# A change to a kernel

A Trainium2 kernel in raw Bass. Each change is traced through the code before it is run; then its result is given, and at the end why.

## The inputs

From the reference program:

~~~python
kernel_name = 'mk_audio_tower_d2_tok_audfeat256_r4_16f496'
~~~

The reference program's inputs, by name, type and shape:

~~~text
x: float32 [64, 375, 16]
L0_tok_W: float32 [64, 256]
L0_tok_b: float32 [64]
L0_tok_gamma: float32 [64]
L0_tok_beta: float32 [64]
L0_attn_Wq: float32 [64, 64]
L0_attn_bq: float32 [64]
L0_attn_Wk: float32 [64, 64]
L0_attn_bk: float32 [64]
L0_attn_Wv: float32 [64, 64]
L0_attn_bv: float32 [64]
L0_attn_Wl: float32 [64, 64]
L0_attn_bl: float32 [64]
L0_attn_gamma: float32 [64]
L0_attn_beta: float32 [64]
L0_ffn_router_w: float32 [32, 64]
L0_ffn_router_b: float32 [32]
L0_ffn_W1: float32 [32, 64, 16]
L0_ffn_b1: float32 [32, 16]
L0_ffn_W2: float32 [32, 16, 64]
L0_ffn_b2: float32 [32, 64]
L1_attn_kw1: float32 [64, 64]
L1_attn_kb1: float32 [64]
L1_attn_kw2: float32 [32, 64]
L1_attn_kb2: float32 [32]
L1_attn_qw1: float32 [64, 64]
L1_attn_qb1: float32 [64]
L1_attn_qw2: float32 [32, 64]
L1_attn_qb2: float32 [32]
L1_attn_vw: float32 [64, 64]
L1_attn_vb: float32 [64]
L1_ffn_sW1: float32 [64, 64]
L1_ffn_sb1: float32 [64]
L1_ffn_sW2: float32 [64, 128]
L1_ffn_sb2: float32 [128]
L1_ffn_sW3: float32 [128, 64]
L1_ffn_sb3: float32 [64]
L1_ffn_eW1: float32 [4, 64, 128]
L1_ffn_eb1: float32 [4, 128]
L1_ffn_eW2: float32 [4, 128, 64]
L1_ffn_eb2: float32 [4, 64]
L1_ffn_eW3: float32 [4, 64, 64]
L1_ffn_eb3: float32 [4, 64]
L1_ffn_gW: float32 [64, 4]
L1_ffn_gb: float32 [4]
~~~

## The kernel

This version passes the check below. Parts that the changes do not touch are left out, as marked.

~~~python
from contextlib import ExitStack
import numpy as np
import concourse.bass as bass
from concourse import mybir
B, SEQ, FEAT = 64, 375, 16
PATCH, STRIDE, D = 16, 8, 64
TOK = (SEQ - PATCH) // STRIDE + 1
BLOCKS = TOK + PATCH // STRIDE - 1
P = 128
HALVES = P // D
HB = B // HALVES
CHUNKS = 4
CB = HB // CHUNKS
CW = CB * TOK
PADW = CW + D - TOK
CJ = CB // 2
TT = 60
NT = CW // (2 * TT)
NE, NH = 32, 16
MT = NE * NH // P
KP = 32
SH1, SH2, EH1, EH2, EX = 64, 128, 128, 64, 4
BANKS = 8
BIG = 2.0 ** 100
EPS = 1e-5
PI = float(np.float32(np.pi))
F32 = mybir.dt.float32
F32R = mybir.dt.float32r
BF16 = mybir.dt.bfloat16
ALU = mybir.AluOpType
ACT = mybir.ActivationFunctionType
LN_EXP = "natural_log_exp_and_others"
AX = mybir.AxisListType
PACK = [
    ("tokW", P), ("center", P), ("tokb", 1), ("tokg", 1), ("tokbeta", 1),
    ("mean", P), ("Wq", P), ("Wk", P), ("Wv", P), ("Wl", P), ("bq", 1), ("bk", 1), ("bv", 1), ("bl", 1),
    ("bng", 1), ("bnb", 1), ("avg", P), ("ident", P),
    ("router", HALVES * NE), ("routerb", HALVES * NE), ("rank", HALVES * NE),
    ("W1", MT * P), ("M1", MT * P), ("W2", MT * D), ("B2", HALVES * P),
    ("kw1", P), ("qw1", P), ("kw2", P), ("qw2", P), ("vw", P), ("vb", CB * D), ("causal", TOK),
    ("kb1", 1), ("qb1", 1), ("kb2", 1), ("qb2", 1), ("fold", 1), ("sbias", 1),
    ("gW", HALVES * EX), ("gb", HALVES * EX), ("grank", HALVES * EX),
    ("sW1", P), ("sW2", HALVES * P), ("sW3", D), ("eW1", EX * P), ("eW2", EX * D),
    ("eW3", 2 * D), ("eB3", P), ("gsel", HALVES * 2 * P),
    ("sb1", 1), ("sb2", 1), ("sb3", 1), ("eb1", EX), ("eb2", 2),
]
COL, WIDTH = {}, dict(PACK)
_at = 0
for _n, _w in PACK:
    COL[_n] = _at
    _at += _w
PACKW = _at
CUT1 = COL["mean"]
CUT2 = COL["router"]
HID_ACT, HID_DVE = (0, 1, 3, 5, 6), (2, 4, 7)
GT_AT, GATES_IN = 3, ((), (0, 1), (2,), (3,))
E1_ACT = ((0, 1, 3, 4, 5, 7), (0, 2, 4, 6), (0, 2, 4, 6), (0, 2, 4, 6))
RELU_ACT = 2
LG_BEHIND, LG_AT = 3, 1
BN_AFTER = 1
OH_AT = 4
AHEAD = 2
def live(c):
    return 0 <= c < CHUNKS
def psum_plan():
    plan, uses, drains, release, count = {}, [0] * BANKS, [0] * BANKS, [0] * BANKS, 0
    readers = {"k": 2}
    def fill(tile, hold=8):
        nonlocal count
        b = release.index(min(release))
        after = drains[b] + readers.get(tile[0], 1)
        plan[tile] = (b, uses[b], drains[b], after)
        uses[b] += 1
        drains[b] = after
        release[b] = count + hold
        count += 1
    fill("setup", 1)
    for s in range(CHUNKS + 9):
        for tile, behind, hold in (("tok", 0, 12), ("var0", 1, 4), ("cen1", 2, 12), ("var1", 3, 4), ("q", 4, 4),
                                   ("k", 4, 5), ("s", 5, 7), ("v", 5, 5), ("pta", 7, 5), ("ptb", 7, 5),
                                   ("pv", 8, 5), ("wl", 9, 5)):
            if live(s - behind):
                fill((tile, s - behind), hold)
    for c in range(CHUNKS):
        if c == BN_AFTER:
            fill("bn1", 4)
        fill(("cen2", c), 12)
    for s in range(CHUNKS + 4):
        for tile, behind, hold in (("lg", LG_BEHIND, 7), ("var2", 1, 3)):
            if live(s - behind) and (tile, s - behind) != ("lg", CHUNKS - 1):
                fill((tile, s - behind), hold)
    for c in range(CHUNKS + 6):
        if live(c):
            for i in range(HALVES * MT):
                if c == 0 and i == 0:
                    fill(("oh", 0, 0), 4), fill(("oh", 0, 1), 4)
                fill(("hid", c, i))
                if c == 0 and i == max(LG_AT, AHEAD - 1):
                    fill(("lg", CHUNKS - 1), 7)
                if i == OH_AT and live(c + 1):
                    fill(("oh", c + 1, 0), 6), fill(("oh", c + 1, 1), 6)
        if live(c - 1):
            fill(("moe", c - 1), 6)
        if live(c - 2):
            fill(("cen3", c - 2), 16)
        if live(c - 3):
            fill(("var3", c - 3), 4)
        if live(c - 6):
            fill(("q1", c - 6), 6)
        if live(c - 5):
            fill(("k1", c - 5), 6)
        if c == 7:
            fill(("v3", 0), 5)
    for c in range(CHUNKS):
        fill(("k2", c)), fill(("q2", c))
    for c in range(1, CHUNKS):
        fill(("v3", c), 5)
    for s in range(CHUNKS + 4):
        for tile, behind, hold in (("st", 0, 4), ("ret", 1, 4), ("cen4", 2, 9), ("var4", 3, 3), ("s1", 4, 4)):
            if tile == "s1" and s == 4:
                fill("gate", 12)
            if live(s - behind):
                fill((tile, s - behind), hold)
    for c in range(CHUNKS):
        fill(("s2a", c)), fill(("s2b", c))
    for c in range(CHUNKS + 1):
        if live(c):
            for i in range(HALVES * EX):
                fill(("e1", c, i))
                if i == GT_AT:
                    for g in GATES_IN[c]:
                        fill(("gt", g), 8)
        if c:
            for i in (0, 2):
                fill(("e2", c - 1, i)), fill(("e2", c - 1, i + 1)), fill(("g", c - 1, i)), fill(("g", c - 1, i + 1))
            fill(("fin", c - 1))
    return plan
def audio_tower_kernel(nc, xblk, wpack, out):
    plan = psum_plan()
    each = range(CHUNKS)
    with ExitStack() as ctx:
        def sb(name, *free, dt=F32):
            return ctx.enter_context(nc.sbuf_tensor(name, [P, *free], dt))
        def sem(name):
            return ctx.enter_context(nc.semaphore(name))
        bank = [ctx.enter_context(nc.psum_tensor(f"bank{i}", [P, 512], F32)) for i in range(BANKS)]
        filled = [sem(f"filled{i}") for i in range(BANKS)]
        drained = [sem(f"drained{i}") for i in range(BANKS)]
        GT = CHUNKS * NT * HALVES
        W = sb("W", PACKW)
        X = sb("X", CHUNKS, HALVES, CB, BLOCKS)
        tokW = sb("tokW_centred", 2 * D + 1)
        eps = sb("eps", 1)
        sq = sb("sq", CHUNKS, CW)
        lnv = sb("lnv", CHUNKS, CW)
        rstd = sb("rstd", CHUNKS, CW)
        z = sb("z", CHUNKS, CW)
        h0 = sb("h0", CHUNKS, CW)
        x1 = sb("x1", CHUNKS, PADW)
        q = sb("q", CHUNKS, PADW)
        diag = sb("diag", CHUNKS, CB, HALVES, TOK)
        v = sb("v", CHUNKS, CJ, HALVES, D)
        mx = sb("mx", CHUNKS, CB)
        e = sb("e", CHUNKS, PADW)
        rsum = sb("rsum", CHUNKS, CB)
        rinv = sb("rinv", CHUNKS, CB)
        pT = sb("pT", CHUNKS, CB, 2, TOK)
        stats = sb("stats", CHUNKS, 6)
        bn = sb("bn", 12)
        h01 = sb("h01", CHUNKS, CW)
        x2 = sb("x2", CHUNKS, PADW)
        lmx = sb("lmx", CHUNKS, NT * HALVES)
        first = sb("first", CHUNKS, NT * HALVES, NE)
        onehot = sb("onehot", 2, NT, HALVES, 2, NE, dt=BF16)
        xs = sb("xs", 2, HALVES, CHUNKS, CW, dt=F32R)
        ident_b = sb("ident_b", P, dt=BF16)
        ident_r = sb("ident_r", P, dt=F32R)
        w1s = sb("w1s", 2, MT, P, dt=F32R)
        e1s = sb("e1s", 2, EX, P, dt=F32R)
        center_r = sb("center_r", P, dt=F32R)
        b2s = sb("b2s", HALVES, P, dt=F32R)
        b3s = sb("b3s", P, dt=F32R)
        gsel = sb("gsel", 4, P, dt=F32R)
        hid = sb("hid", 2, HALVES * MT, CW)
        gl = sb("gl", GT, EX)
        ga = sb("ga", GT, EX)
# ... lines 187 to 205 left out
        def w(name, lo=0, n=None, rows=slice(0, P)):
            n = WIDTH[name] if n is None else n
            return W[rows, COL[name] + lo:COL[name] + lo + n]
# ... lines 209 to 211 left out
        CONSTANTS = 9
# ... lines 213 to 229 left out
        def ps(tile, rows=slice(0, P), n=CW):
            return bank[plan[tile][0]][rows, 0:n]
        def claim(pe, tile):
            b, use, before, _ = plan[tile]
            if use:
                pe.wait_ge(drained[b], before)
        def full(tile):
            return filled[plan[tile][0]]
        def arrived(eng, tile):
            b, use, _, _ = plan[tile]
            eng.wait_ge(filled[b], use + 1)
        def free(tile):
            return drained[plan[tile][0]]
        def evacuated(eng, tile):
            b, _, _, after = plan[tile]
            eng.wait_ge(drained[b], after)
        def y_wait(eng, c):
            eng.wait_ge(*((y_ready, c + 1) if c < RELU_ACT else (y2_ready, c - RELU_ACT + 1)))
# ... lines 248 to 250 left out
        def _(sp):
# ... lines 252 to 256 left out
            for r in range(2):
                for c in each:
                    n = CHUNKS * r + c
                    if r:
                        arrived(sp, ("hid", c, HALVES * MT - 1))
                    for part, src, ready, count in ((0, xh, xh_ready, n + 1), (1, xl, xl_ready[c], r + 1)):
                        sp.wait_ge(ready, count)
# ... lines 264 to 273 left out
        def _(pe):
            mm = nc.tensor.matmul
            def centre(i, src, c):
                t = (f"cen{i}", c)
                claim(pe, t)
                mm(ps(t), w("center"), src[:, c, 0:CW], start=True, stop=True).then_inc(full(t), 1)
            def centre_parts(i, c):
                t = (f"cen{i}", c)
                pe.wait_ge(weights_split, SPLITS)
                pe.wait_ge(hlo_ready, c + 1)
                claim(pe, t)
                mm(ps(t), center_r[:, :], hh[:, c, :], start=True, stop=False)
                mm(ps(t), center_r[:, :], hlo[:, c, :], start=False, stop=True).then_inc(full(t), 1)
            def variance(i, c):
                pe.wait_ge(sq_ready[i], c + 1)
                t = (f"var{i}", c)
                claim(pe, t)
                mm(ps(t), w("mean"), sq[:, c, :], start=True, stop=True).then_inc(full(t), 1)
            def values(t, x, weight):
                claim(pe, t)
                c = t[1]
                for b in range(CB):
                    j, s = b // 2, b % 2
                    last = mm(bank[plan[t][0]][half[s], j * P:j * P + P], x[:, c, b * TOK:b * TOK + D],
                              w(weight), start=True, stop=True)
                last.then_inc(full(t), 1)
            def products(t, stationary, diagonal):
                claim(pe, t)
                c = t[1]
                for b in range(CB):
                    j, s = b // 2, b % 2
                    last = mm(bank[plan[t][0]][half[s], 2 * j * TOK:2 * (j + 1) * TOK],
                              stationary[:, c, b * TOK:b * TOK + D], diagonal[:, c, b, :, :], start=True, stop=True)
                last.then_inc(full(t), 1)
            def weighted_values(t, pairs):
                claim(pe, t)
                c = t[1]
                for j in range(CJ):
                    for h in range(HALVES):
                        last = mm(bank[plan[t][0]][half[h], 2 * j * TOK:2 * (j + 1) * TOK],
                                  v[:, c, j, h, :], pairs[:, c, HALVES * j + h, :, :], start=True, stop=True)
                last.then_inc(full(t), 1)
# ... lines 316 to 379 left out
            def router_logits(c):
                t = ("lg", c)
                pe.wait_ge(w_loaded[2], 16)
                evacuated(pe, ("cen2", c))
                claim(pe, t)
                for i in range(2 * NT):
                    u, r = i // 2, i % 2
                    last = mm(bank[plan[t][0]][half[r], u * HALVES * NE:(u + 1) * HALVES * NE],
                              x2[:, c, i * TT:i * TT + D], w("router"), start=True, stop=True)
                last.then_inc(full(t), 1)
            for s in range(CHUNKS + 4):
                if live(s):
                    y_wait(pe, s)
                    mm(ps(("cen2", s)), w("center"), hl[:, s, 0:CW], start=False, stop=True).then_inc(full(("cen2", s)), 1)
                if 0 <= s - LG_BEHIND < CHUNKS - 1:
                    router_logits(s - LG_BEHIND)
                if live(s - 1):
                    variance(2, s - 1)
            def one_hot_rows(c):
                pe.wait_ge(oh_ready, c + 1)
                for h in range(HALVES):
                    t = ("oh", c, h)
                    claim(pe, t)
                    for u in range(NT):
                        last = mm(bank[plan[t][0]][half[1], 2 * u * TT:2 * (u + 1) * TT],
                                  onehot[:, c % 2, u, h].rearrange("p i e -> p (i e)"),
                                  ident_b[:, :].rearrange("p (s t) -> p s t", s=2)[:, :, 0:TT], start=True, stop=True)
                    last.then_inc(full(t), 1)
            def hidden(c, i):
                t = ("hid", c, i)
                claim(pe, t)
                mm(ps(t), w1s[:, 0, i % MT, :], xs[:, 0, i // MT, c, :], start=True, stop=False)
            def hidden_own(c, i):
                t = ("hid", c, i)
                mm(ps(t), w1s[:, 1, i % MT, :], xs[:, 1, i // MT, c, :], start=False, stop=True).then_inc(full(t), 1)
            for c in range(CHUNKS + 6):
                if live(c):
# ... lines 417 to 422 left out
                    for h in range(HALVES):
                        evacuated(pe, ("oh", c, h))
                    for i in range(HALVES * MT):
                        if i >= AHEAD:
                            hidden(c, i)
                        hidden_own(c, i)
                        if c == 0 and i == LG_AT:
                            router_logits(CHUNKS - 1)
                        if i == OH_AT and live(c + 1):
                            one_hot_rows(c + 1)
                if live(c - 1):
                    t = ("moe", c - 1)
                    claim(pe, t)
                    for h in range(HALVES):
                        mm(ps(t), b2s[:, h, :], xs[:, 1, h, c - 1, :], start=(h == 0), stop=False)
                    for m in range(MT):
                        for h in range(HALVES):
                            evacuated(pe, ("hid", c - 1, h * MT + m))
                            last = mm(ps(t, half[h]), w("W2", m * D, D), hid[:, (c - 1) % 2, h * MT + m, :],
                               start=False, stop=(m == MT - 1))
                    last.then_inc(full(t), 1)
                if live(c - 2):
# ... lines 445 to 516 left out
                                              ident_r[:, :].rearrange("p (s t) -> p s t", s=2)[:, :, 0:TT],
                                              start=True, stop=True)
                                last.then_inc(full(t), 1)
                if c:
                    evacuated(pe, ("gt", c - 1))
                    for h in range(HALVES):
                        for pair in range(2):
                            i = 2 * h + pair
                            t = ("e2", c - 1, i)
                            claim(pe, t)
                            for j in range(2):
                                x = 2 * pair + j
                                evacuated(pe, ("e1", c - 1, h * EX + x))
                                last = mm(ps(t, half[j]), w("eW2", x * D, D), hid[:, (c - 1) % 2, h * EX + x, :],
                                          start=True, stop=True)
                            last.then_inc(full(t), 1)
                        for pair in range(2):
                            i = 2 * h + pair
                            t = ("g", c - 1, i)
                            claim(pe, t)
                            mm(ps(t), gsel[:, i, :], gT[:, c - 1, :], start=True, stop=True).then_inc(full(t), 1)
                    t = ("fin", c - 1)
                    claim(pe, t)
                    mm(ps(t), b3s[:, :], gT[:, c - 1, :], start=True, stop=False)
                    for h, n in enumerate(("s2a", "s2b")):
                        evacuated(pe, (n, c - 1))
                        mm(ps(t, half[h]), w("sW3"), s2[h][:, c - 1, :], start=False, stop=False)
                    for pair in range(2):
                        for h in range(HALVES):
                            evacuated(pe, ("g", c - 1, 2 * h + pair))
                            last = mm(ps(t, half[h]), w("eW3", pair * D, D), ge[:, (c - 1) % 2, 2 * h + pair, :],
                                      start=False, stop=(pair == 1))
                    last.then_inc(full(t), 1)
        @block.scalar
        def _(act):
            f = nc.scalar.activation
            def square(i, tile, c, bias=0.0):
                arrived(act, (tile, c))
                f(sq[:, c, :], ps((tile, c)), ACT.Square, bias=bias).then_inc(sq_ready[i], 1)
            def log_variance(i, c):
                t = (f"var{i}", c)
                arrived(act, t)
                f(lnv[:, c, :], ps(t), ACT.Ln, bias=eps[:, 0:1]).then_inc(free(t), 1)
            def deviation(i, c):
                evacuated(act, (f"var{i}", c))
                f(rstd[:, c, :], lnv[:, c, :], ACT.Exp, scale=-0.5).then_inc(rstd_ready[i], 1)
            def split_hi(x, tile, c):
                evacuated(act, (tile, c))
                f(xh[:, c, :], x[:, c, 0:CW], ACT.Copy).then_inc(xh_ready, 1)
            act.dma_start(X[:, 0], xblk[:, 0]).then_inc(x_loaded[0], 16)
            act.preload_act_table_set(LN_EXP)
            act.wait_ge(constants, 1)
            evacuated(act, "setup")
            for s in range(CHUNKS + 9):
                if live(s):
                    square(0, "tok", s, tokW[:, 2 * D:2 * D + 1])
                if live(s - 1):
                    log_variance(0, s - 1)
                if live(s - 1):
                    deviation(0, s - 1)
                if live(s - 2):
                    square(1, "cen1", s - 2)
                if live(s - 3):
                    log_variance(1, s - 3)
                if live(s - 3):
                    deviation(1, s - 3)
                if live(s - 4):
                    c = s - 4
                    act.wait_ge(w_loaded[1], 16)
                    arrived(act, ("q", c))
                    f(q[:, c, 0:CW], ps(("q", c)), ACT.Identity, bias=w("bq")).then_inc(free(("q", c)), 1)
                    act.wait_ge(constants, CONSTANTS)
                    arrived(act, ("k", c))
                    f(diag[half[1], c, :, 1, :], ps(("k", c), half[1]).rearrange("p (b t) -> p b t", t=TOK),
                      ACT.Identity, bias=w("bk", rows=half[1])).then_inc(free(("k", c)), 1)
                if live(s - 5):
                    c = s - 5
                    evacuated(act, ("s", c))
                    f(e[:, c, 0:CW], e[:, c, 0:CW], ACT.Exp, scale=1.0 / D).then_inc(e_ready, 1)
                    arrived(act, ("v", c))
                    f(v[:, c].rearrange("p j h d -> p (j h d)"), ps(("v", c), n=CB * D), ACT.Copy)\
                        .then_inc(free(("v", c)), 1)
                if live(s - 7):
                    c = s - 7
                    arrived(act, ("pta", c))
                    for r in range(2):
                        rows = slice(D * r, D * r + TOK)
                        last = f(pT[rows, c, 0:4, r, :],
                                 bank[plan[("pta", c)][0]][rows, :].rearrange("p (g s n) -> p g s n", s=2, n=D)[:, :, r, 0:TOK],
                                 ACT.Copy)
                    last.then_inc(free(("pta", c)), 1)
                if live(s - 9):
                    c = s - 9
                    act.wait_ge(stats_ready, c + 1)
                    f(hl[:, c, 0:CW], ps(("wl", c)), ACT.Identity, bias=w("bl")).then_inc(free(("wl", c)), 1)
            act.wait_ge(bn_step, 4)
            f(bn[:, 5:6], bank[plan["bn1"][0]][:, 1:2], ACT.Ln, bias=bn[:, 4:5]).then_inc(free("bn1"), 1)
            evacuated(act, "bn1")
            f(bn[:, 6:7], bn[:, 5:6], ACT.Exp, scale=-0.5).then_inc(bn_rstd, 1)
            act.wait_ge(bn_step, 6)
            for c in range(RELU_ACT):
                f(hl[:, c, 0:CW], hl[:, c, 0:CW], ACT.Relu, bias=bn[:, 8:9], scale=bn[:, 7:8]).then_inc(y_ready, 1)
            def route_rows(c):
                for h in range(HALVES):
                    t = ("oh", c, h)
                    arrived(act, t)
                    f(xs[half[1], 1, h, c, :], ps(t, half[1]), ACT.Copy).then_inc(free(t), 1)
            for s in range(CHUNKS + 2):
                if live(s):
                    square(2, "cen2", s)
                if live(s - 1):
                    log_variance(2, s - 1)
                if s == CHUNKS + 1:
                    route_rows(0)
                if live(s - 2):
                    split_hi(x2, "cen2", s - 2)
                if live(s - 1):
                    deviation(2, s - 1)
            for c in range(CHUNKS + 4):
                if 0 <= c - 2 < CHUNKS - 1:
                    evacuated(act, ("moe", c - 2))
                    f(hh[:, c - 2, :], h2[:, c - 2, :], ACT.Copy).then_inc(hh_ready, 1)
                if live(c):
                    if c >= 2:
                        arrived(act, ("moe", c - 2))
                    for i in HID_ACT:
                        t = ("hid", c, i)
                        arrived(act, t)
                        f(hid[:, c % 2, i, :], ps(t), ACT.Relu).then_inc(free(t), 1)
                        if i == OH_AT - 1 and live(c + 1):
                            route_rows(c + 1)
                if live(c - 2):
                    square(3, "cen3", c - 2)
                if live(c - 3):
                    log_variance(3, c - 3)
                    deviation(3, c - 3)
            act.preload_act_table(ACT.Tanh)
            for c in each:
                for n, dst in (("k1", k1), ("q1", q1)):
                    arrived(act, (n, c))
                    f(dst[:, c, 0:CW], ps((n, c)), ACT.Tanh, bias=w(n[0] + "b1")).then_inc(free((n, c)), 1)
            for c in each:
                for n, dst in (("k2", kf), ("q2", qf)):
                    arrived(act, (n, c))
                    f(dst[:, c, 0:CW], ps((n, c)), ACT.Tanh, bias=w(n[0] + "b2")).then_inc(free((n, c)), 1)
            act.preload_act_table(ACT.Sin)
            for c in each:
                act.wait_ge(k_folded, c + 1)
                f(kf[:, c, 0:CW], kf[:, c, 0:CW], ACT.Sin, bias=w("sbias"), scale=PI).then_inc(kf_ready, 1)
                act.wait_ge(q_folded, c + 1)
                for h in range(HALVES):
                    last = f(diag[half[h], c, :, h, :], qf[half[h], c, 0:CW].rearrange("p (b t) -> p b t", t=TOK),
                             ACT.Sin, bias=w("sbias", rows=half[h]), scale=PI)
                last.then_inc(qf_ready, 1)
            act.preload_act_table_set(LN_EXP)
            for s in range(2, CHUNKS + 4):
                if live(s - 2):
                    square(4, "cen4", s - 2)
                if live(s - 3):
                    log_variance(4, s - 3)
                    deviation(4, s - 3)
                if live(s - 4):
                    c = s - 4
                    split_hi(x4, "cen4", c)
                    arrived(act, ("s1", c))
                    f(s1[:, c, :], ps(("s1", c)), ACT.Relu, bias=w("sb1")).then_inc(free(("s1", c)), 1)
            act.wait_ge(gate_step, 2)
            f(ga[:, :, :], gl[:, :, :], ACT.Exp).then_inc(gate_exp, 1)
            for c in each:
                for h, n in enumerate(("s2a", "s2b")):
                    arrived(act, (n, c))
                    f(s2[h][:, c, :], ps((n, c)), ACT.Relu, bias=w("sb2")).then_inc(free((n, c)), 1)
            act.wait_ge(gate_step, 17)
            f(gs[:, 5, :], gs[:, 4, :], ACT.Exp).then_inc(gate_exp, 1)
            for c in range(CHUNKS + 1):
                if c < CHUNKS:
                    if c >= 2:
                        arrived(act, ("e2", c - 2, 3))
                    for i in E1_ACT[c]:
                        t = ("e1", c, i)
                        arrived(act, t)
                        f(hid[:, c % 2, i, :], ps(t), ACT.Relu, bias=w("eb1", i % EX, 1)).then_inc(free(t), 1)
                        if i == 4 and c == 1:
                            t = ("gt", 0)
                            arrived(act, t)
                            f(gT[:, 0, :], ps(t), ACT.Copy).then_inc(free(t), 1)
                if c:
                    for i in range(4):
                        t = ("e2", c - 1, i)
                        arrived(act, t)
                        if c >= 3:
                            evacuated(act, ("g", c - 3, i))
                        f(e2[:, (c - 1) % 2, i, :], ps(t), ACT.Relu, bias=w("eb2", i % 2, 1)).then_inc(free(t), 1)
        @block.gpsimd
        def _(pool):
            pool.memset(eps[:, :], EPS).then_inc(constants, 1)
            for t in (x1, q, e, x2):
                pool.memset(t[:, :, CW:PADW], 0.0).then_inc(constants, 1)
            pool.memset(twice[:, :, :, :, TOK:D].rearrange("p c g i m -> p (c g i) m"), 0.0).then_inc(constants, 1)
            for t in (diag, pT):
                pool.memset(t[:, :, :, :, :], 0.0).then_inc(constants, 1)
            pool.memset(gp[:, :, :, :].bitcast(F32), 0.0).then_inc(constants, 1)
            for c in each:
                pool.wait_ge(h0_ready, c + 1)
                evacuated(pool, ("cen1", c))
                pool.tensor_tensor(h01[:, c, :], h0[:, c, :], x1[:, c, 0:CW], ALU.add).then_inc(h01_ready, 1)
            for c in each:
                pool.wait_ge(inv_ready, c + 1)
                pool.tensor_tensor(twice[:, c, :, 1, 0:TOK], e[:, c, 0:CW].rearrange("p (g m) -> p g m", m=TOK),
                                   rinv[:, c, :].rearrange("p (g o) -> p g o", o=1).broadcast_to([P, CB, TOK]),
                                   ALU.mult).then_inc(p_ready[1], 1)
            pool.wait_ge(w_loaded[1], 16)
            pool.tensor_copy(ident_b[:, :], w("ident")).then_inc(weights_split, 1)
            pool.wait_ge(w_loaded[2], 16)
            n = 1
            def split_lo(x, c, count):
                pool.wait_ge(xh_ready, count)
                pool.tensor_tensor(xl[:, c, :], x[:, c, 0:CW], xh[:, c, :], ALU.subtract).then_inc(xl_ready[c], 1)
            for name, dst in (("W1", w1s[:, 0].rearrange("p m k -> p (m k)")),
                              ("M1", w1s[:, 1].rearrange("p m k -> p (m k)")),
                              ("B2", b2s[:, :, :].rearrange("p h m -> p (h m)")),
                              ("ident", ident_r), ("center", center_r), ("gsel", gsel), ("eW1", e1s), ("eB3", b3s[:, :])):
                if name == "ident":
                    assert n == SPLITS1
                    for c in each:
                        split_lo(x2, c, c + 1)
                src = w(name)
                if name in ("ident", "center", "gsel"):
                    flat = dst[:, :] if name != "gsel" else dst[:, :, :].rearrange("p i m -> p (i m)")
                    pool.tensor_copy(flat, src).then_inc(weights_split, 1)
                    n += 1
                elif name in ("W1", "M1", "B2", "eB3"):
                    pool.tensor_copy(dst, src).then_inc(weights_split, 1)
                    n += 1
                    for rows in {"W1": (), "M1": (half[0], slice(D + NE, P)), "B2": (slice(D + NE, P),), "eB3": (half[1],)}[name]:
                        pool.wait_ge(weights_split, n)
                        pool.tensor_tensor(dst[rows], w(name, rows=rows), dst[rows], ALU.subtract)\
                            .then_inc(weights_split, 1)
                        n += 1
                else:
                    hi, lo = (dst[:, i].rearrange("p x m -> p (x m)") for i in range(2))
                    pool.tensor_copy(hi, src).then_inc(weights_split, 1)
                    n += 1
                    pool.wait_ge(weights_split, n)
                    pool.tensor_tensor(lo, src, hi, ALU.subtract).then_inc(weights_split, 1)
                    n += 1
                pool.wait_ge(weights_split, n)
            assert n == SPLITS
            for c in range(CHUNKS - 1):
                pool.wait_ge(hh_ready, c + 1)
                pool.tensor_tensor(hlo[:, c, :], h2[:, c, :], hh[:, c, :], ALU.subtract).then_inc(hlo_ready, 1)
# ... lines 768 to 770 left out
        def _(dve):
            tt, ts, stt = nc.vector.tensor_tensor, nc.vector.tensor_scalar, nc.vector.scalar_tensor_tensor
            def across(column, n):
                return column.rearrange("p (g o) -> p g o", o=1).broadcast_to([column.shape[0], column.shape[1], n])
            def normalise(i, dst, c):
                dve.wait_ge(rstd_ready[i], c + 1)
                t = (f"cen{i}", c)
                tt(dst[:, c, 0:CW], ps(t), rstd[:, c, :], ALU.mult).then_inc(free(t), 1)
# ... lines 779 to 794 left out
                    dve.wait_ge(w_loaded[1], 16)
                    dve.wait_ge(constants, CONSTANTS)
                    arrived(dve, ("k", c))
                    ts(diag[half[0], c, :, 0, :], ps(("k", c), half[0]).rearrange("p (b t) -> p b t", t=TOK),
                       w("bk", rows=half[0]), None, ALU.add).then_inc(free(("k", c)), 1)
                if live(s - 5):
                    c = s - 5
                    arrived(dve, ("s", c))
                    scores = ps(("s", c)).rearrange("p (b m) -> p b m", b=CB)
                    nc.vector.reduce_max(mx[:, c, :], scores, AX.X).then_inc(max_ready, 1)
                    dve.wait_ge(max_ready, c + 1)
                    tt(e[:, c, 0:CW].rearrange("p (b m) -> p b m", b=CB), scores, across(mx[:, c, :], TOK),
                       ALU.subtract).then_inc(free(("s", c)), 1)
                if live(s - 6):
                    c = s - 6
                    ec = e[:, c, 0:CW].rearrange("p (b m) -> p b m", b=CB)
                    dve.wait_ge(e_ready, c + 1)
                    nc.vector.reduce_sum(rsum[:, c, :], ec, AX.X).then_inc(sum_ready, 1)
                    dve.wait_ge(sum_ready, c + 1)
                    nc.vector.reciprocal(rinv[:, c, :], rsum[:, c, :]).then_inc(inv_ready, 1)
                    dve.wait_ge(inv_ready, c + 1)
                    tt(twice[:, c, :, 0, 0:TOK], ec, across(rinv[:, c, :], TOK), ALU.mult).then_inc(p_ready[0], 1)
                if live(s - 7):
                    c = s - 7
                    arrived(dve, ("ptb", c))
                    for r in range(2):
                        rows = slice(D * r, D * r + TOK)
                        last = nc.vector.tensor_copy(
                            pT[rows, c, 4:8, r, :],
                            bank[plan[("ptb", c)][0]][rows, :].rearrange("p (g s n) -> p g s n", s=2, n=D)[:, :, r, 0:TOK])
                    last.then_inc(free(("ptb", c)), 1)
                if live(s - 8):
                    c = s - 8
                    arrived(dve, ("pv", c))
                    ts(at[:, c, :], ps(("pv", c)), w("bv"), None, ALU.add).then_inc(free(("pv", c)), 1)
                if live(s - 9):
                    c = s - 9
                    arrived(dve, ("wl", c))
                    nc.vector.bn_stats(stats[:, c, :], ps(("wl", c))).then_inc(stats_ready, 1)
            dve.wait_ge(stats_ready, CHUNKS)
            nc.vector.bn_aggr(bn[:, 0:2], stats[:, :, :]).then_inc(bn_step, 1)
            arrived(dve, "bn1")
            mean = bank[plan["bn1"][0]][:, 0:1]
            tt(bn[:, 3:4], bn[:, 0:1], mean, ALU.subtract).then_inc(bn_step, 1)
            stt(out=bn[:, 2:3], in0=mean, scalar=-1.0, in1=w("bl"), op0=ALU.mult, op1=ALU.subtract).then_inc(bn_step, 1)
            dve.wait_ge(bn_step, 2)
            stt(out=bn[:, 4:5], in0=bn[:, 3:4], scalar=bn[:, 3:4], in1=eps[:, 0:1], op0=ALU.mult, op1=ALU.add)\
                .then_inc(bn_step, 1)
            dve.wait_ge(bn_rstd, 1)
            tt(bn[:, 7:8], bn[:, 6:7], w("bng"), ALU.mult).then_inc(bn_step, 1)
            dve.wait_ge(bn_step, 5)
            stt(out=bn[:, 8:9], in0=bn[:, 2:3], scalar=bn[:, 7:8], in1=w("bnb"), op0=ALU.mult, op1=ALU.add)\
                .then_inc(bn_step, 1)
            dve.wait_ge(bn_step, 6)
            for c in range(RELU_ACT, CHUNKS):
                evacuated(dve, ("wl", c))
                ts(hl[:, c, 0:CW], hl[:, c, 0:CW], bn[:, 7:8], bn[:, 8:9], ALU.mult, ALU.add).then_inc(y_step, 1)
            for c in range(RELU_ACT, CHUNKS):
                dve.wait_ge(y_step, c - RELU_ACT + 1)
                ts(hl[:, c, 0:CW], hl[:, c, 0:CW], 0.0, None, ALU.max).then_inc(y2_ready, 1)
            for c in each:
                y_wait(dve, c)
                dve.wait_ge(h01_ready, c + 1)
                tt(h1[:, c, :], h01[:, c, :], hl[:, c, 0:CW], ALU.add).then_inc(h1_ready, 1)
            def logits(c):
                t = ("lg", c)
                arrived(dve, t)
                tt(lg[:, c].rearrange("p (u h) e -> p u (h e)", u=NT),
                   ps(t, n=NT * HALVES * NE).rearrange("p (u g) -> p u g", u=NT),
                   w("routerb").rearrange("p (o g) -> p o g", o=1).broadcast_to([P, NT, HALVES * NE]),
                   ALU.add).then_inc(free(t), 1)
            def largest(c):
                evacuated(dve, ("lg", c))
                nc.vector.reduce_max(lmx[:, c, :], lg[:, c], AX.X).then_inc(route_step[c], 1)
            def mark(c):
                dve.wait_ge(route_step[c], 1)
                tt(first[:, c], lg[:, c], across(lmx[:, c, :], NE), ALU.is_equal).then_inc(route_step[c], 1)
            def rank_marks(c):
                dve.wait_ge(route_step[c], 2)
                by_tile = first[:, c].rearrange("p (u h) e -> p u (h e)", u=NT)
                tt(by_tile, by_tile, w("rank").rearrange("p (o g) -> p o g", o=1).broadcast_to([P, NT, HALVES * NE]),
                   ALU.mult).then_inc(route_step[c], 1)
            def first_rank(c):
                dve.wait_ge(route_step[c], 3)
                nc.vector.reduce_max(lmx[:, c, :], first[:, c], AX.X).then_inc(route_step[c], 1)
            def one_hot(c):
                dve.wait_ge(route_step[c], 4)
                if c >= 2:
                    arrived(dve, ("oh", c - 2, 1))
                groups = NT * HALVES
                tt(onehot[:, c % 2].rearrange("p u h i e -> p (u h) i e"),
                   first[:, c].rearrange("p g (i e) -> p g i e", i=1).broadcast_to([P, groups, 2, NE]),
                   lmx[:, c, :].rearrange("p (g i e) -> p g i e", i=1, e=1).broadcast_to([P, groups, 2, NE]),
                   ALU.is_equal).then_inc(oh_ready, 1)
            normalise(2, x2, 0)
            logits(0)
            largest(0)
            normalise(2, x2, 1)
            mark(0)
            rank_marks(0)
            first_rank(0)
            normalise(2, x2, 2)
            one_hot(0)
            logits(1)
            largest(1)
            normalise(2, x2, 3)
            mark(1)
            logits(2)
            rank_marks(1)
            largest(2)
            first_rank(1)
            logits(3)
            one_hot(1)
            mark(2)
            largest(3)
            rank_marks(2)
            mark(3)
            first_rank(2)
            rank_marks(3)
            one_hot(2)
            first_rank(3)
            for c in range(CHUNKS + 4):
                if live(c):
                    if c >= 2:
                        arrived(dve, ("moe", c - 2))
                    for i in HID_DVE:
                        t = ("hid", c, i)
                        arrived(dve, t)
                        ts(hid[:, c % 2, i, :], ps(t), 0.0, None, ALU.max).then_inc(free(t), 1)
                    if c == 0:
                        one_hot(3)
                if live(c - 1):
                    t = ("moe", c - 1)
                    arrived(dve, t)
                    stt(out=h2[:, c - 1, :], in0=ps(t), scalar=0.0, in1=h1[:, c - 1, :],
                        op0=ALU.max, op1=ALU.add).then_inc(free(t), 1)
                if live(c - 3):
                    normalise(3, x3, c - 3)
            def layer1_values(c):
                t = ("v3", c)
                arrived(dve, t)
                tt(v[:, c].rearrange("p j h d -> p (j h d)"), ps(t, n=CB * D), w("vb"), ALU.add).then_inc(free(t), 1)
            layer1_values(0)
            for c in each:
                for n, folded, dst in (("k2", k_folded, kf), ("q2", q_folded, qf)):
                    evacuated(dve, (n, c))
                    stt(out=dst[:, c, 0:CW], in0=dst[:, c, 0:CW], scalar=w("fold"), in1=dst[:, c, 0:CW],
                        op0=ALU.mult, op1=ALU.min).then_inc(folded, 1)
            for c in range(1, CHUNKS):
                layer1_values(c)
            for s in range(CHUNKS + 4):
                if live(s):
                    t = ("st", s)
                    arrived(dve, t)
                    for r in range(2):
                        rows = slice(D * r, D * r + TOK)
                        last = tt(pT[rows, s, :, r, :], ps(t, rows).rearrange("p (g n) -> p g n", n=TOK),
                                  w("causal", rows=rows).rearrange("p (o n) -> p o n", o=1).broadcast_to([TOK, CB, TOK]),
                                  ALU.mult)
                    last.then_inc(free(t), 1)
                if live(s - 1):
                    t = ("ret", s - 1)
                    arrived(dve, t)
                    tt(h3[:, s - 1, :], ps(t), h2[:, s - 1, :], ALU.add).then_inc(free(t), 1)
                if live(s - 3):
                    normalise(4, x4, s - 3)
            arrived(dve, "gate")
            G = slice(0, P)
            tt(gl[G].rearrange("p (t h) e -> p t (h e)", h=HALVES),
               ps("gate", G, GT * EX).rearrange("p (t g) -> p t g", g=HALVES * EX),
               w("gb", rows=G).rearrange("p (o g) -> p o g", o=1).broadcast_to([P, GT // HALVES, HALVES * EX]),
               ALU.add).then_inc(free("gate"), 1)
            evacuated(dve, "gate")
            rank = w("grank", 0, EX, G).rearrange("p (o e) -> p o e", o=1).broadcast_to([P, GT, EX])
            nc.vector.reduce_max(gs[G, 0, :], gl[G], AX.X).then_inc(gate_step, 1)
            dve.wait_ge(gate_step, 1)
            tt(gl[G], gl[G], across(gs[G, 0, :], EX), ALU.subtract).then_inc(gate_step, 1)
            dve.wait_ge(gate_exp, 1)
            nc.vector.reduce_sum(gs[G, 1, :], ga[G], AX.X).then_inc(gate_step, 1)
            dve.wait_ge(gate_step, 3)
            nc.vector.reciprocal(gs[G, 2, :], gs[G, 1, :]).then_inc(gate_step, 1)
            dve.wait_ge(gate_step, 4)
            tt(ga[G], ga[G], across(gs[G, 2, :], EX), ALU.mult).then_inc(gate_step, 1)
            dve.wait_ge(gate_step, 5)
            nc.vector.reduce_max(gs[G, 0, :], ga[G], AX.X).then_inc(gate_step, 1)
            dve.wait_ge(gate_step, 6)
            tt(gc[G], ga[G], across(gs[G, 0, :], EX), ALU.is_equal).then_inc(gate_step, 1)
            dve.wait_ge(gate_step, 7)
            tt(gc[G], gc[G], rank, ALU.mult).then_inc(gate_step, 1)
            dve.wait_ge(gate_step, 8)
            nc.vector.reduce_max(gs[G, 3, :], gc[G], AX.X).then_inc(gate_step, 1)
            dve.wait_ge(gate_step, 9)
            tt(gm1[G], gc[G], across(gs[G, 3, :], EX), ALU.is_equal).then_inc(gate_step, 1)
            dve.wait_ge(gate_step, 10)
            stt(out=gl[G], in0=gm1[G], scalar=-2.0, in1=ga[G], op0=ALU.mult, op1=ALU.add).then_inc(gate_step, 1)
            dve.wait_ge(gate_step, 11)
            nc.vector.reduce_max(gs[G, 1, :], gl[G], AX.X).then_inc(gate_step, 1)
            dve.wait_ge(gate_step, 12)
            tt(gc[G], gl[G], across(gs[G, 1, :], EX), ALU.is_equal).then_inc(gate_step, 1)
            dve.wait_ge(gate_step, 13)
            tt(gc[G], gc[G], rank, ALU.mult).then_inc(gate_step, 1)
            dve.wait_ge(gate_step, 14)
            nc.vector.reduce_max(gs[G, 3, :], gc[G], AX.X).then_inc(gate_step, 1)
            dve.wait_ge(gate_step, 15)
            tt(gm2[G], gc[G], across(gs[G, 3, :], EX), ALU.is_equal).then_inc(gate_step, 1)
            tt(gs[G, 4, :], gs[G, 1, :], gs[G, 0, :], ALU.subtract).then_inc(gate_step, 1)
            dve.wait_ge(gate_exp, 2)
            ts(gs[G, 6, :], gs[G, 5, :], 1.0, None, ALU.add).then_inc(gate_step, 1)
            dve.wait_ge(gate_step, 18)
            nc.vector.reciprocal(gs[G, 2, :], gs[G, 6, :]).then_inc(gate_step, 1)
            dve.wait_ge(gate_step, 19)
            tt(gs[G, 7, :], gs[G, 5, :], gs[G, 2, :], ALU.mult).then_inc(gate_step, 1)
            tt(gm1[G], gm1[G], across(gs[G, 2, :], EX), ALU.mult).then_inc(gate_step, 1)
            dve.wait_ge(gate_step, 20)
            tt(gm2[G], gm2[G], across(gs[G, 7, :], EX), ALU.mult).then_inc(gate_step, 1)
            dve.wait_ge(gate_step, 22)
            tt(gsum[G], gm1[G], gm2[G], ALU.add).then_inc(gate_step, 1)
            dve.wait_ge(gate_step, 23)
            gates = gsum[:, :, :].rearrange("p (t h) e -> p t (h e)", h=HALVES)
            parts = gp[:, :, :, :].rearrange("p c u (r k g) -> p (c u) r k g", r=2, g=HALVES * EX)
            hi, lo = parts[:, :, :, 0, :], parts[:, :, :, 1, :]
            gates = gates.rearrange("p t (r g) -> p t r g", r=1).broadcast_to([P, CHUNKS * NT, 2, HALVES * EX])
            nc.vector.tensor_copy(hi, gates).then_inc(gate_step, 1)
            dve.wait_ge(gate_step, 24)
            tt(lo, gates, hi, ALU.subtract).then_inc(gp_ready, 1)
            for c in range(CHUNKS + 1):
                if c < CHUNKS:
                    if c >= 2:
                        arrived(dve, ("e2", c - 2, 3))
                    for i in range(HALVES * EX):
                        if i not in E1_ACT[c]:
                            t = ("e1", c, i)
                            arrived(dve, t)
                            ts(hid[:, c % 2, i, :], ps(t), w("eb1", i % EX, 1), 0.0, ALU.add, ALU.max)\
                                .then_inc(free(t), 1)
                        if i == 5 and c:
                            t = ("gt", c)
                            arrived(dve, t)
                            nc.vector.tensor_copy(gT[:, c, :], ps(t)).then_inc(free(t), 1)
                if c:
                    for i in range(4):
                        t = ("g", c - 1, i)
                        arrived(dve, t)
                        evacuated(dve, ("e2", c - 1, i))
                        tt(ge[:, (c - 1) % 2, i, :], ps(t), e2[:, (c - 1) % 2, i, :], ALU.mult).then_inc(free(t), 1)
                    t = ("fin", c - 1)
                    arrived(dve, t)
                    stt(out=res[:, c - 1, :], in0=ps(t), scalar=w("sb3"), in1=h3[:, c - 1, :],
                        op0=ALU.add, op1=ALU.add).then_inc(free(t), 1)
def pack_weights(a):
    pack = np.zeros((P, PACKW), np.float32)
    def put(name, block, row=0, lo=0):
        pack[row:row + block.shape[0], COL[name] + lo:COL[name] + lo + block.shape[1]] = block
    def both(name, block):
        for h in range(HALVES):
            put(name, block, D * h, block.shape[1] * h)
    def column(name, vec, lo=0):
        for r in range(0, P, len(vec)):
            put(name, vec[:, None], r, lo)
# ... lines 1054 to 1067 left out
    pack[:, COL["avg"]:COL["avg"] + P] = np.tile(np.float32(0.5) * eye, (2, 2))
    put("ident", np.eye(P, dtype=np.float32))
    both("router", a["L0_ffn_router_w"].T)
    put("routerb", np.tile(a["L0_ffn_router_b"], (P, HALVES)))
    put("rank", np.tile(np.arange(NE, 0, -1, dtype=np.float32), (P, HALVES)))
# ... lines 1073 to 1081 left out
    for r in (D, D + NE):
        put("M1", own.reshape(NE, NE * NH), r)
    for m in range(MT):
        put("W2", w2[m * P:m * P + P], 0, m * D)
    for n in "kq":
        both(n + "w1", a[f"L1_attn_{n}w1"].T)
        both(n + "w2", np.tile(a[f"L1_attn_{n}w2"].T, (1, 2)))
# ... lines 1089 to 1091 left out
    put("vb", np.tile(a["L1_attn_vb"], (P, CB)))
# ... lines 1093 to 1098 left out
    put("gb", np.tile(a["L1_ffn_gb"], (P, HALVES)))
    put("grank", np.tile(np.arange(EX, 0, -1, dtype=np.float32), (P, HALVES)))
# ... lines 1101 to 1120 left out
def kernel(**inputs):
# ... lines 1122 to 1127 left out
    args = [nc.dram_tensor(n, v.shape, F32, kind="ExternalInput").ap() for n, v in arrays.items()]
    out = nc.dram_tensor("out", (P, CHUNKS, CW), F32, kind="ExternalOutput").ap()
# ... lines 1130 to 1134 left out
~~~

## The check

Each version is built for the chip and then run in the instruction-level simulator with its race detector on. The run must end, and the outputs must be finite and agree with the reference within bounds. A version can fail by a data race, a semaphore race, a deadlock, NaN or inf, wrong values, a read of memory that it has not written, or a refusal by the build. The simulator fills memory that was never written with NaN and refuses most reads of bytes that still belong to an earlier tile.

## Change 1, to the kernel above

~~~diff
--- before.py
+++ after.py
@@ -52,7 +52,7 @@
 PACKW = _at
 CUT1 = COL["mean"]
 CUT2 = COL["router"]
-HID_ACT, HID_DVE = (0, 1, 3, 5, 6), (2, 4, 7)
+HID_ACT = ((0, 1, 2, 3, 4, 5, 6), *[(0, 1, 3, 5, 6)] * 3)
 GT_AT, GATES_IN = 3, ((), (0, 1), (2,), (3,))
 E1_ACT = ((0, 1, 3, 4, 5, 7), (0, 2, 4, 6), (0, 2, 4, 6), (0, 2, 4, 6))
 RELU_ACT = 2
@@ -639,7 +639,7 @@
                 if live(c):
                     if c >= 2:
                         arrived(act, ("moe", c - 2))
-                    for i in HID_ACT:
+                    for i in HID_ACT[c]:
                         t = ("hid", c, i)
                         arrived(act, t)
                         f(hid[:, c % 2, i, :], ps(t), ACT.Relu).then_inc(free(t), 1)
@@ -917,7 +917,7 @@
                 if live(c):
                     if c >= 2:
                         arrived(dve, ("moe", c - 2))
-                    for i in HID_DVE:
+                    for i in sorted(set(range(HALVES * MT)) - set(HID_ACT[c])):
                         t = ("hid", c, i)
                         arrived(dve, t)
                         ts(hid[:, c % 2, i, :], ps(t), 0.0, None, ALU.max).then_inc(free(t), 1)
~~~

### Trace

1. Hunks in order.
   - Hunk 1: `HID_ACT` becomes a tuple of four tuples. Entry 0 is (0,1,2,3,4,5,6) and entries 1 to 3 are (0,1,3,5,6). `HID_DVE` goes.
   - Hunk 2: the scalar loop takes `HID_ACT[c]`. It touches `hid[:, c % 2, i, :]`, the banks of `("hid", c, i)`, and `filled`/`drained` of those banks.
   - Hunk 3: the vector loop takes the complement over `range(HALVES * MT)`.

2. Do the two lists cover each tile once? MT = 32*16/128 = 4, so there are 8 tiles. `*[(0, 1, 3, 5, 6)] * 3` unpacks the tripled list, giving length 4, and `live(c)` keeps c in 0..3. For c=0 the vector set is {7}; for c=1, 2 and 3 it is {2,4,7}, as before. Only tiles 2 and 4 of chunk 0 move. Each tile still gets one `.then_inc(free(t), 1)`, matching `readers.get(tile[0], 1)`.

3. Are the moved operations legal and equal in value? `f(hid[:, c % 2, i, :], ps(t), ACT.Relu)` is the form already used for tile 0: ScalarE reads PSUM and writes fp32 SBUF. Max with 0 and Relu agree. The preceding functions are Square, Ln and Exp, and Relu is filler in every set according to the Trainium skill's ScalarE activation page, so no new table is needed. Closed.

4. Can the scalar queue lock up? Its chunk 0 order is now hid 0,1,2,3, then `route_rows(1)` because `i == OH_AT - 1`, then 4,5,6. `route_rows(1)` waits for both ("oh",1,h) tiles. PE fills these at `if i == OH_AT and live(c + 1)`, after `hidden_own(0, 4)`. Tile 4 was drained by the vector engine and is now drained only behind `route_rows(1)`. If either oh tile were planned onto the bank of ("hid",0,4), `claim` would wait on a drain that waits on the fill.

5. The plan decides this. Let ("hid",0,4) have count n, so its release is n+8. Backwards: hid 3 at n-1 gives n+7, hid 2 at n-2 gives n+6, lg 3 at n-3 with hold 7 gives n+4, hid 1 gives n+4, hid 0 gives n+3, and oh(0,1) at n-6 with hold 4 gives n-2. The last cen2 fill precedes those by seven lg/var2 fills: it is at n-15 with hold 12, giving n-3. Older holds cannot reach n+8 either: a hold of at most 12 would need count n-4 or later.

6. Thus seven banks release below n+8 when oh(1,0) is placed, and `release.index(min(release))` cannot choose hid 4's bank. oh(1,0) then has n+1+6 = n+7, still below n+8, so oh(1,1) avoids it too. The suspected cycle does not exist.

7. Can another occupant block those claims? hid 0 to 3 drain before `route_rows(1)` on the scalar queue. oh(0,h) drain in `route_rows(0)`, earlier still. lg 2 and lg 3 drain in `logits(2)` and `logits(3)`, which the vector engine issues before `one_hot(1)` and before its hid loop. PE's `oh_ready >= 2` comes from `one_hot(1)`. None waits on hid 4. If the two oh tiles shared a bank, the scalar engine would drain h=0 before waiting on h=1. Closed.

8. Vector chunk 0: it waits for hid(0,7), then `one_hot(3)` waits for `arrived(dve, ("oh", 1, 1))`. PE fills oh(1,1) at i=4, before tile 7. The claims of hid 5, 6 and 7 can need hid 4 at worst, and the scalar queue reaches it once oh(1,1) has landed. `onehot[:, 1]` is still protected against PE's reads by that wait. Chunks 1 to 3 keep their split.

9. Who orders `hid`? In `moe` for chunk 0, `evacuated(pe, ("hid", c - 1, h * MT + m))` waits for the bank's drain count, incremented by the writing activation on completion. At c=2 the vector engine overwrites slots 2 and 4 of buffer 0 after `arrived(dve, ("moe", c - 2))`; that matmul followed the scalar writes and the reads. The write-after-write across engines is ordered.

10. Can mixed increments on `drained[b]` race? The scalar activation first runs `arrived(act, t)`. PE made that fill only after `claim` saw all earlier drains of the bank. Increments for different tiles on one bank are therefore serial, and the next occupant waits for this one. The same chain prevents a PSUM bank conflict. The left-out views and PE lines 417 to 422 are not settled here; no printed line conflicts.

11. Forecast: it passes. The riskiest access is the scalar drain of ("hid",0,4) behind `route_rows(1)`. `b = release.index(min(release))`, with release n+8 against at most n+7 elsewhere, keeps both oh tiles off that bank.

Verdict before the run: it passes the check (chance of passing: 95 in 100).

### Result

The version passed the check.

## Why change 1 passed

A near version deadlocked:

~~~text
DeadlockException: Deadlock detected!
simulate(): machine quiescent with 22 timeline(s) still parked — deadlock:
  core 0 I-1440: parked on SemWait { wait: SyncWait { sync_type: semaphore, id: 103, ant_name: Some("filled3"), wait_mode: sem_ge_imm, wait_value: Some(10), wait_reg: None }, receive_overhead_ns: 8 }
  core 0 I-1765: parked on SemWait { wait: SyncWait { sync_type: semaphore, id: 174, ant_name: Some("hh_ready"), wait_mode: sem_ge_imm, wait_value: Some(1), wait_reg: None }, receive_overhead_ns: 35 }
[cut]
~~~

From that version to this one:

~~~diff
--- before.py
+++ after.py
@@ -53,11 +53,11 @@
 CUT1 = COL["mean"]
 CUT2 = COL["router"]
-HID_ACT, HID_DVE = (0, 1, 3, 5, 6), (2, 4, 7)
+HID_ACT = ((0, 1, 2, 3, 4, 5, 6), *[(0, 1, 3, 5, 6)] * 3)
 GT_AT, GATES_IN = 3, ((), (0, 1), (2,), (3,))
 E1_ACT = ((0, 1, 3, 4, 5, 7), (0, 2, 4, 6), (0, 2, 4, 6), (0, 2, 4, 6))
 RELU_ACT = 2
-LG_BEHIND, LG_AT = 3, 3
+LG_BEHIND, LG_AT = 3, 1
 BN_AFTER = 1
-OH_AT = 5
+OH_AT = 4
 AHEAD = 2
 def live(c):
@@ -640,5 +640,5 @@
                     if c >= 2:
                         arrived(act, ("moe", c - 2))
-                    for i in HID_ACT:
+                    for i in HID_ACT[c]:
                         t = ("hid", c, i)
                         arrived(act, t)
@@ -918,5 +918,5 @@
                     if c >= 2:
                         arrived(dve, ("moe", c - 2))
-                    for i in HID_DVE:
+                    for i in sorted(set(range(HALVES * MT)) - set(HID_ACT[c])):
                         t = ("hid", c, i)
                         arrived(dve, t)
~~~

The easiest break is a trigger inside the loop that the change rewrites. The scalar engine drains the next chunk's one-hot tiles only when `if i == OH_AT - 1 and live(c + 1)` holds for some `i` in its own list. With `OH_AT = 4` that index is 3, which stands in (0,1,2,3,4,5,6) and in (0,1,3,5,6), so `route_rows(c + 1)` still runs once for each of chunks 0, 1 and 2.

The near version has `OH_AT = 5` with `(0, 1, 3, 5, 6)`. Index 4 belongs to the vector engine, so `route_rows(1)` is never issued. PE fills `("oh", 1, h)`, but nothing drains it, and `evacuated(pe, ("oh", c, h))` in chunk 1 cannot pass. `("moe", 0)` comes after that block on PE, so it is never filled. The scalar engine cannot reach its first `hh_ready` increment, and Pool stays parked on `hh_ready` at 1, as printed. The `filled3` wait at 10 is likely a consumer of a later tile; the message does not name it.

The rule comes from the code: every fill needs its planned drain. The new list also moves tile 4 behind `route_rows(1)`. The plan keeps both oh tiles off that bank, n+8 against at most n+7.

On a chip. No chip run of this version is shown, and a pass in the simulator leaves that open.

The trace in hindsight. The forecast was right. Steps 4 to 6 decided the cycle that this change could newly create, and their counts hold: three lg and four var2 fills make seven, cen2 of chunk 3 is at n-15 and releases at n-3, and oh(1,0) gives n+7. 

The coverage is incomplete. Step 4 quotes `i == OH_AT - 1` for chunk 0 only, and step 8 says "Chunks 1 to 3 keep their split" without checking that 3 is in their list. That membership is what the near version lacks. Step 10 leaves lines 417 to 422 open; the pass settles that doubt for the simulator.

To carry over. When tiles are redistributed between engines by index lists, check that every index that triggers other work inside one engine's loop is still in that engine's list for each chunk that needs it. Then check that a tile moved behind such a wait does not hold the bank which that wait's fill must claim.
